# A change to a kernel

A Trainium2 kernel in raw Bass. Each change is traced through the code before it is run; then its result is given, and at the end why.

## The inputs

From the reference program:

~~~python
kernel_name = 'mk_conv_seq_d2_conv_nchw384_r2_936206'
~~~

The reference program's inputs, by name, type and shape:

~~~text
x: float32 [32, 192, 32, 32]
L0_conv_qkv_w: float32 [192, 576]
L0_conv_qkv_b: float32 [576]
L0_conv_proj_w: float32 [192, 192]
L0_conv_proj_b: float32 [192]
L0_conv_rel_bias: float32 [225, 12]
L0_conv_norm1_g: float32 [192]
L0_conv_norm1_b: float32 [192]
L0_conv_norm2_g: float32 [192]
L0_conv_norm2_b: float32 [192]
L0_conv_fc1_w: float32 [192, 768]
L0_conv_fc1_b: float32 [768]
L0_conv_fc2_w: float32 [768, 192]
L0_conv_fc2_b: float32 [192]
L1_conv_gamma1: float32 [192]
L1_conv_beta1: float32 [192]
L1_conv_w_qkv: float32 [192, 576]
L1_conv_b_qkv: float32 [576]
L1_conv_w_proj: float32 [192, 192]
L1_conv_b_proj: float32 [192]
L1_conv_gamma2: float32 [192]
L1_conv_beta2: float32 [192]
L1_conv_w_fc1: float32 [192, 768]
L1_conv_b_fc1: float32 [768]
L1_conv_w_fc2: float32 [768, 192]
L1_conv_b_fc2: float32 [192]
~~~

## The kernel

This version passes the check below. Parts that the changes do not touch are left out, as marked.

~~~python
from contextlib import ExitStack
import concourse.bass as bass
from concourse import mybir
F32 = mybir.dt.float32
F16 = mybir.dt.float16
BF16 = mybir.dt.bfloat16
ALU = mybir.AluOpType
ACT = mybir.ActivationFunctionType
AX = mybir.AxisListType
IMAGES, C, SIDE = 32, 192, 32
HEADS, HD = 12, 16
PAIRS = HEADS // 2
WS, SHIFT = 8, 4
WIN = WS * WS
TOK = 2 * WIN
TILES = SIDE * SIDE // TOK
LAYERS = 2
STEPS = LAYERS * TILES
GROUP = 4
PHASES = STEPS // GROUP
HID = 4 * C
HC = HID // 128
CB = 64
WSCALE = 64.0
UNSCALE = 1.0 / WSCALE
QSCALE = HD ** -0.5
VW = HD + 1
CREDIT = 4
FIRST, LAST = 4, 4 + STEPS
EPS = 1e-5
KINDS = 4
REGIONS = 4
def visit(n):
    layer, group = ((1, 1), (0, 1), (1, 0), (0, 0))[n // GROUP % PHASES]
    return layer, group * GROUP + n % GROUP
def visit_in_layer(n):
    layer, _ = visit(n)
    return (n + (0 if layer else GROUP)) // (2 * GROUP) * GROUP + n % GROUP
def mlp_phase(s):
    return (s - FIRST) // GROUP - 1, (s - FIRST) % GROUP
def window_pieces(t):
    i, jp = t // 2, t % 2
    rows = [(0, WS, WS * i + SHIFT)] if i < 3 else [(0, SHIFT, SIDE - SHIFT), (SHIFT, SHIFT, 0)]
    cols = [(0, 2, 0, WS, SHIFT)] if jp == 0 else [
        (0, 1, 0, WS, 2 * WS + SHIFT), (1, 1, 0, SHIFT, SIDE - SHIFT), (1, 1, SHIFT, SHIFT, 0)]
    return [(w0, nw, r0, nr, c0, nc, row, col) for r0, nr, row in rows for w0, nw, c0, nc, col in cols]
def box_pairs(t, tile_view, image_view):
    tv = tile_view.rearrange("p k (w r c) -> p k w r c", w=2, r=WS)
    iv = image_view.rearrange("p k (r c) -> p k r c", r=SIDE)
    out = []
    for w0, nw, r0, nr, c0, nc, row, col in window_pieces(t):
        if nw == 2:
            for k in range(2):
                out.append((tv[:, k, :, r0:r0 + nr, :],
                            iv[:, k, row:row + nr, col:col + 2 * WS].rearrange("p r (w c) -> p w r c", w=2)))
        else:
            out.append((tv[:, :, w0, r0:r0 + nr, c0:c0 + nc], iv[:, :, row:row + nr, col:col + nc]))
    return out
def swin_program(nc, x, layers, rel_bias, ident_in, q_mask_in, k_mask_in, out):
    H2 = C // 2
    with ExitStack() as ctx:
        def sb(name, shape, dt):
            return ctx.enter_context(nc.sbuf_tensor(name, shape, dt))
        def sem(name):
            return ctx.enter_context(nc.semaphore(name))
        banks = [ctx.enter_context(nc.psum_tensor(f"bank{i}", [128, 512], F32)) for i in range(4)]
        ps_s = ctx.enter_context(nc.psum_tensor("ps_s", [128, 2, 512], F32))
        ps_t = ctx.enter_context(nc.psum_tensor("ps_t", [128, 2, 512], F32))
        ps_tr, ps_o, ps_qk, ps_v = banks
# ... lines 70 to 73 left out
        ident16 = sb("ident16", [128, 128], F16)
        pair_ident = sb("pair_ident", [128, 128], F16)
        neg_ident = sb("neg_ident", [128, 128], BF16)
        ones_row = sb("ones_row", [1, 128], F32)
        q_mask = sb("q_mask", [128, REGIONS], F32)
        k_mask = sb("k_mask", [128, KINDS + 1, REGIONS], F32)
        rel = sb("rel", [128, WIN, HEADS], F32)
# ... lines 81 to 87 left out
        rowsum = sb("rowsum", [1, 2 * C], F32)
        w_qkv = [sb(f"w_qkv{l}", [128, 4, 3 * C], F16) for l in range(LAYERS)]
        w_proj = [sb(f"w_proj{l}", [128, 4, C], F16) for l in range(LAYERS)]
        w_fc1 = [sb(f"w_fc1{l}", [128, 4, HID], F16) for l in range(LAYERS)]
        w_fc2 = [sb(f"w_fc2{l}", [128, 2, HC, C], F16) for l in range(LAYERS)]
        row16 = sb("row16", [1, 2 * C], F16)
        b_proj = [sb(f"b_proj{l}", [128, C], F32) for l in range(LAYERS)]
        b_fc1 = [sb(f"b_fc1{l}", [128, HC], F32) for l in range(LAYERS)]
        b_fc2 = [sb(f"b_fc2{l}", [128, C], F32) for l in range(LAYERS)]
        x_img = sb("x_img", [H2, 2, SIDE * SIDE], F32)
        x_win = sb("x_win", [H2, 2, SIDE * SIDE], F32)
        y_img = sb("y_img", [H2, 2, SIDE * SIDE], F32)
        x_new = sb("x_new", [128, GROUP, C], F32)
        x_mid = sb("x_mid", [128, GROUP, C], F32)
        x_tok = sb("x_tok", [128, TILES, C], F32)
        bn6 = sb("bn6", [128, 2, 2, 6], F32)
        mv = sb("mv", [128, 2, 2, 2], F32)
        nmean = sb("nmean", [128, 2, 2], F32)
        vare = sb("vare", [128, 2, 2], F32)
# ... lines 107 to 124 left out
        ot = sb("ot", [128, 2, 3, TOK], F16)
# ... lines 126 to 130 left out
        folded = sem("folded")
        made = sem("made")
        dve_chain = sem("dve_chain")
        tables = sem("tables")
        pool_chain = sem("pool_chain")
        COUNT = {name: STEPS for name in (
            "bn1a bn1 ln1a ln1b ln1 bias1 hi1 lo1 tr1 xt_done qk_mm v_mm mask_set qk_hi qk_lo v_hi v_lo tqk q_evac "
            "k_evac s_mm max_done shift exp_done tp p_hi p_lo pv o_evac inv_done o_norm o_hi o_lo to ot_done "
            "pr resid1 bn2a bn2 ln2a ln2b ln2 bias2 hi2 lo2 tr2 ht_done fc2 resid2").split()}
        AHEAD = dict.fromkeys(COUNT, GROUP)
        COUNT |= {name: PHASES * HC for name in ("fc1", "gelu", "h_hi", "h_lo")}
        AHEAD |= {name: HC for name in ("fc1", "gelu", "h_hi", "h_lo")}
# ... lines 143 to 145 left out
        S = {name: sem(name) for name in COUNT}
# ... lines 147 to 149 left out
        def when(eng, it, name, n):
            eng.wait_ge(S[name], it * COUNT[name] + (n + 1 + AHEAD[name] + CREDIT))
        def stream(n, which):
            layer, t = visit(n)
            return x_tok[:, t, :] if layer else (x_new, x_mid)[which][:, t % GROUP, :]
        def run(eng, slot):
            for s in range(-2 * GROUP, FIRST):
                slot(0, s, lambda n: n >= -GROUP)
            with eng.Fori(0, IMAGES) as it:
                for s in range(FIRST, LAST):
                    slot(it, s, lambda n: True)
            for s in range(LAST, STEPS + GROUP + 8):
                slot(IMAGES - 1, s, lambda n: n < STEPS + GROUP)
        def v_places(n, par, w, part):
            src = ps_v[w * WIN:(w + 1) * WIN, 0:C].rearrange("p (g a d) -> p g a d", a=2, d=HD)[:, :, par]
            return src, v_blk[par * 64:par * 64 + 64, n % 2, part, :, par, w, 0:HD]
        block = ctx.enter_context(nc.Block())
        A, B = slice(CB, C), slice(0, CB)
# ... lines 168 to 171 left out
            def twice(v, a, n):
                return bass.AP(tensor=v.tensor, offset=v.offset + a, ap=[[0, 2], [n, CB], [1, n]])
            def column(v, a):
                return v[a:a + 128].rearrange("(c a) -> c a", a=1)
# ... lines 176 to 212 left out
            def next_image(it):
                sp.wait_ge(x_ordered, 2 * it + 2)
                following = (it + 1) % IMAGES
                sp.dma_start(x_img[:, :, :], x[following if isinstance(it, int) else sp.snap(following)]
                             .rearrange("(k p) h w -> p k (h w)", k=2)).then_inc(x_loaded, 16)
            def store(image):
                sp.dma_start(out[image].rearrange("(k p) h w -> p k (h w)", k=2), y_img[:, :, :])\
                    .then_inc(y_stored, 16)
# ... lines 221 to 229 left out
        W_DMAS = [7, 2, 3, 1]
        @block.tensor
        def _(pe):
# ... lines 233 to 236 left out
            for l in range(LAYERS):
                sA1, sB1 = cols[:, l, 1, 0:1], cols[0:CB, l, 1, 1:2]
                sA2, sB2 = cols[:, l, 3, 0:1], cols[0:CB, l, 3, 1:2]
                pe.wait_ge(norm_in[l], 16 * 8)
                pe.wait_ge(w_in[4 * l], 16 * W_DMAS[0])
                pe.wait_ge(made, 1 + 4 * l)
                mm(ps_qk[0:1, 0:2 * C], sA1, stage[:, 0, 0, 0:2 * C], start=True, stop=False)
                mm(ps_qk[0:1, 0:2 * C], sB1, stage[0:CB, 0, 1, 0:2 * C], start=False, stop=True)
                for j, cs in enumerate((slice(2 * C + CB, 3 * C), slice(2 * C, 2 * C + CB))):
                    m = cs.stop - cs.start
                    mm(ps_v[0:m, j:j + 1], stage[:, 0, 0, cs], sA1, start=True, stop=False)
                    last = mm(ps_v[0:m, j:j + 1], stage[0:CB, 0, 1, cs], sB1, start=False, stop=True)
                last.then_inc(folded, 1)
                pe.wait_ge(w_in[4 * l + 1], 16 * W_DMAS[1])
                pe.wait_ge(made, 2 + 4 * l)
                mm(ps_o[0:1, 0:C], vcol[:, 0:1], stage[:, 1, 0, 0:C], start=True, stop=False)
                mm(ps_o[0:1, 0:C], vcol[0:CB, 1:2], stage[0:CB, 1, 1, 0:C], start=False, stop=True).then_inc(folded, 1)
                pe.wait_ge(w_in[4 * l + 2], 16 * W_DMAS[2])
                for m in range(HC):
                    cs = slice(m * 128, (m + 1) * 128)
                    mm(ps_s[:, 0, m:m + 1], stage[:, 0, 0, cs], sA2, start=True, stop=False)
                    last = mm(ps_s[:, 0, m:m + 1], stage[0:CB, 0, 1, cs], sB2, start=False, stop=True)
                last.then_inc(folded, 1)
                pe.wait_ge(made, 3 + 4 * l)
                mm(ps_t[:, 0, 0:2 * C], ones_row[:, :], rowsum[:, :], start=True, stop=True).then_inc(folded, 1)
            pe.wait_ge(made, 1 + 4 * LAYERS)
            pe.wait_ge(tables, 1)
            def slot(it, s, live):
                def ge(name, n):
                    when(pe, it, name, n)
                def take_tr(reader, n):
                    ge(*tr_reader)
                    tr_reader[:] = [reader, n]
                def contract(dst, w, lhs_tile, n0, n1, last_block=1):
                    for i, (blk, part) in enumerate(((0, 0), (2, 0), (0, 1), (1, 2), (last_block, 3))):
                        last = mm(dst, lhs_tile(blk), w[:, part, n0:n1], start=(i == 0), stop=(i == 4))
                    return last
                def transpose3(dst16, src):
                    nc.tensor.transpose(dst16[:, 0:TOK], src[:, 0, A], ident16[:, :])
                    for part in range(2):
                        nc.tensor.transpose(dst16[part * CB:(part + 1) * CB, TOK:2 * TOK], src[:, part, B], ident16[:, :])
                    return nc.tensor.transpose(dst16[:, 2 * TOK:3 * TOK], src[:, 1, A], ident16[:, :])
                def x_transpose(n):
                    layer, t = visit(n)
                    take_tr("x_in", visit_in_layer(n))
                    if t % GROUP == 0:
                        pe.wait_ge(x_ordered, 2 * (it + (n + GROUP) // STEPS) + t // GROUP + 1)
                    for k in range(2):
                        last = nc.tensor.transpose(ps_tr[:, k * H2:(k + 1) * H2], x_win[:, k, t * TOK:(t + 1) * TOK],
                                                   ident[0:H2, 0:H2])
                    last.then_inc(S["xtr"], 1)
                def norm1_transpose(n):
                    take_tr("xt_done", n)
                    if s == FIRST:
                        ge("y_ready", -1)
                    ge("lo1", n)
                    transpose3(ps_tr16, xs[:, 0, n % 2]).then_inc(S["tr1"], 1)
                def qk_product(n):
                    layer, t = visit(n)
                    ge("resid1", n - 4)
                    ge("xt_done", n)
                    contract(ps_qk[:, 0:2 * C], w_qkv[layer], lambda b: xt[:, n % 2, b, :], 0, 2 * C,
                             last_block=3).then_inc(S["qk_mm"], 1)
                def v_product(n):
                    layer, t = visit(n)
                    if in_v is not None:
                        ge("resid2", in_v)
                    else:
                        ge("v_lo", n - 1)
                    contract(ps_v[:, 0:C], w_qkv[layer], lambda b: xt[:, n % 2, b, :], 2 * C, 3 * C)\
                        .then_inc(S["v_mm"], 1)
                def qk_transpose(n):
                    ge("p_lo", n - 2)
                    ge("qk_lo", n)
                    ge("mask_set", n)
                    for qk_half in range(2):
                        for g in range(PAIRS):
                            h = qk_half * HEADS + 2 * g
                            last = nc.tensor.transpose(ps_t16[qk_half][:, g * TOK:(g + 1) * TOK],
                                                       qk[:, n % 2, h:h + 2].rearrange("p h s d -> p (h s d)"),
                                                       ident16[:, :])
                    last.then_inc(S["tqk"], 1)
# ... lines 319 to 341 left out
                def shift_scores(n):
                    ge("max_done", n)
                    for par in range(2):
                        last = mm(ps_s[:, par, 0:PAIRS * WIN].rearrange("p (g k) -> p g k", g=PAIRS), neg_ident[:, :],
                                  smax[:, n % 2, par, :].unsqueeze(2).broadcast_to([128, PAIRS, WIN]),
                                  start=False, stop=True, skip_group_check=True)
                    last.then_inc(S["shift"], 1)
                def p_transpose(n):
                    if not live(n + 1):
                        ge("p_lo", n - 1)
                    ge("exp_done", n)
                    for g in range(PAIRS):
                        last = nc.tensor.transpose(ps_t[:, g // 3, (g % 3) * TOK:(g % 3 + 1) * TOK],
                                                   p_tok[:, n % 2, g].rearrange("p a k -> p (a k)"), ident[:, :])
                    last.then_inc(S["tp"], 1)
                def pv_product(n):
                    ge("ot_done", n - 1)
                    ge("v_lo", n)
                    ge("p_lo", n)
                    for g in range(PAIRS):
                        for i, (ps, vs) in enumerate(((0, 0), (0, 1), (1, 0))):
                            last = mm(ps_o[:, g * 4 * VW:(g + 1) * 4 * VW], pt[:, n % 2, ps, g, :],
                                      v_blk[:, n % 2, vs, g].rearrange("p a w d -> p (a w d)"),
                                      start=(i == 0), stop=(i == 2))
                    last.then_inc(S["pv"], 1)
                def o_transpose(n):
                    q, at = mlp_phase(s - 1)
                    if q >= -1 and at == 1:
                        ge("resid2", q * GROUP + 1)
                    ge("o_lo", n)
                    transpose3(ps_o16, os[:, n % 2]).then_inc(S["to"], 1)
                def projection(n):
                    layer, t = visit(n)
                    if live(n + 3):
                        ge("qk_lo", n + 3)
                    else:
                        ge("resid1", n - 1)
                    ge("ot_done", n)
                    contract(ps_qk[:, 0:C], w_proj[layer], lambda b: ot[:, n % 2, b, :], 0, C)\
                        .then_inc(S["pr"], 1)
                def norm2_transpose(n):
                    take_tr("ht_done", n)
                    ge("lo2", n)
                    transpose3(ps_tr16, xs[:, 1, n % 2]).then_inc(S["tr2"], 1)
                def hidden(m):
                    layer, _ = visit(p * GROUP)
                    u = p * HC + m
                    if m == 0:
                        ge("ht_done", p * GROUP + GROUP - 1)
                        ge("exp_done", min(s - 1, end))
                    if m >= 2:
                        ge("gelu", u - 2)
                    for i, (part, blk) in enumerate(((0, 0), (0, 2), (1, 0), (2, 1), (3, 1))):
                        last = mm(ps_s[:, u % 2, :], w_fc1[layer][:, part, m * 128:(m + 1) * 128],
                                  ht[:, p % 2, blk, :], start=(i == 0), stop=(i == 4))
                    last.then_inc(S["fc1"], 1)
                def mlp_out(n, bank):
                    layer, t = visit(n)
                    tok = slice((t % GROUP) * TOK, (t % GROUP + 1) * TOK)
                    if n % GROUP == 0:
                        ge("h_lo", p * HC + HC - 1)
                    for m in range(HC):
                        for i, (hs, ws) in enumerate(((0, 0), (0, 1), (1, 0))):
                            last = mm(bank[:, 0:C], hid16[:, hs, m, tok], w_fc2[layer][:, ws, m, :],
                                      start=(m == 0 and i == 0), stop=(m == HC - 1 and i == 2))
                    last.then_inc(S["fc2"], 1)
                def y_transpose(n):
                    layer, t = visit(n)
                    take_tr("y_ready", visit_in_layer(n))
                    ge("resid2", n)
                    for k in range(2):
                        last = nc.tensor.transpose(ps_tr[0:H2, k * TOK:(k + 1) * TOK], x_tok[:, t, k * H2:(k + 1) * H2],
                                                   ident[:, :])
                    last.then_inc(S["otr"], 1)
# ... lines 416 to 482 left out
                def ge(name, n):
                    when(act, it, name, n)
                def x_evac(n):
                    ge("xtr", visit_in_layer(n))
                    copy(stream(n, 0), ps_tr[:, 0:C], ACT.Copy).then_inc(S["x_in"], 1)
                def norm2_hi(n):
                    ge("ln2", n)
                    ge("tr2", n - 2)
                    copy(xs[:, 1, n % 2, 0, :], xn[:, 1, n % 2, :], ACT.Copy).then_inc(S["hi2"], 1)
                def xt_evac(n):
                    ge("tr1", n)
                    copy(xt[:, n % 2, 0:3].rearrange("p b t -> p (b t)"), ps_tr16[:, 0:3 * TOK], ACT.Copy)
                    copy(xt[0:CB, n % 2, 3, :], ps_tr16[0:CB, TOK:2 * TOK], ACT.Copy)\
                        .then_inc(S["xt_done"], 1)
                def ht_evac(n):
                    ge("tr2", n)
                    copy(ht[:, n // GROUP % 2, :, (n % GROUP) * TOK:(n % GROUP + 1) * TOK],
                         ps_tr16[:, 0:3 * TOK].rearrange("p (b t) -> p b t", b=3), ACT.Copy).then_inc(S["ht_done"], 1)
                def qk_hi(n):
                    ge("qk_mm", n)
                    for i, places in enumerate((slice(0, 2), slice(0, 3, 2))):
                        src = ps_qk[:, i * C:(i + 1) * C].rearrange("p (h d) -> p h d", d=HD).unsqueeze(2)
                        last = copy(qk[:, n % 2, i * HEADS:(i + 1) * HEADS, places, :],
                                    src.broadcast_to([128, HEADS, 2, HD]), ACT.Copy, scale=UNSCALE)
                    last.then_inc(S["qk_hi"], 1)
                def v_hi(n):
                    ge("v_mm", n)
                    for par in range(2):
                        for w in range(2):
                            src, dst = v_places(n, par, w, 0)
                            last = copy(dst, src, ACT.Copy, scale=UNSCALE)
                    last.then_inc(S["v_hi"], 1)
                def k_evac(n):
                    ge("tqk", n)
                    copy(kt[:, n % 2].rearrange("p g t -> p (g t)"), ps_t16[1][:, 0:PAIRS * TOK], ACT.Copy)\
                        .then_inc(S["k_evac"], 1)
                def exp(n):
                    ge("shift", n)
                    nc.scalar.activation(p_tok[:, n % 2].rearrange("p g a k -> p a g k"),
                                         ps_s[:, :, 0:PAIRS * WIN].rearrange("p a (g k) -> p a g k", g=PAIRS),
                                         ACT.Exp).then_inc(S["exp_done"], 1)
                def p_hi(n):
                    ge("tp", n)
                    copy(pt[:, n % 2, 0].rearrange("p (b g) t -> p b (g t)", b=2), ps_t[:, :, 0:3 * TOK], ACT.Copy)\
                        .then_inc(S["p_hi"], 1)
                def o_evac(n):
                    ge("pv", n)
                    for w in range(2):
                        rows = slice(w * WIN, (w + 1) * WIN)
                        src = ps_o[rows, 0:4 * PAIRS * VW].rearrange("p (h w d) -> p h w d", w=2, d=VW)[:, :, w]
                        last = copy(o_raw[rows, n % 2], src, ACT.Copy)
                    last.then_inc(S["o_evac"], 1)
                def gelu(m):
                    layer, _ = visit(p * GROUP)
                    u = p * HC + m
                    ge("fc1", u)
                    ge("h_lo", u - 2)
                    nc.scalar.activation(hid[:, u % 2, :], ps_s[:, u % 2, :], ACT.Gelu, bias=b_fc1[layer][:, m:m + 1],
                                         scale=UNSCALE).then_inc(S["gelu"], 1)
                def load_exp():
                    ge("exp_loaded", p - 1)
                    nc.scalar.activation(spare[:, :], half[0:1, :], ACT.Exp).then_inc(S["exp_loaded"], 1)
                def y_evac(n):
                    layer, t = visit(n)
                    ge("otr", visit_in_layer(n))
                    if t == 0:
                        act.wait_ge(y_stored, it * 16 + 16)
                    tile = ps_tr[0:H2, 0:2 * TOK].rearrange("p (k t) -> p k t", k=2)
                    for win, img in box_pairs(t, tile, y_img[:, :, :]):
                        last = copy(img, win, ACT.Copy)
                    last.then_inc(S["y_ready"], 1)
# ... lines 554 to 602 left out
        @block.vector
        def _(dve):
            v = nc.vector
            for name in ("bn1a", "bn1", "qk_lo", "v_lo", "q_evac", "max_done", "p_lo", "inv_done",
                         "ot_done", "resid1", "bn2a", "bn2", "lo2", "h_lo", "resid2"):
                dve.sem_inc(S[name], CREDIT)
            steps = [0]
            def link(ins):
                steps[0] += 1
                ins.then_inc(dve_chain, 1)
                dve.wait_ge(dve_chain, steps[0])
            v.memset(xt[CB:128, :, 3, :], 1.0)
            v.memset(ones_row[:, :], 1.0)
            v.memset(half[:, :], -0.5)
            v.memset(x_tok[:, :, :].rearrange("p t c -> p (t c)"), 0.0)
            v.memset(qk[:, :].rearrange("p r h s d -> p (r h s d)"), 0.0)
            link(v.memset(v_blk[:, :].rearrange("p r s g a w d -> p (r s g a w d)"), 0.0))
            for par in range(2):
                for r in range(2):
                    v.memset(v_blk[par * 64:par * 64 + 64, r, 0, :, par, :, HD:VW], 1.0)
            dve.wait_ge(const_in[0], 16)
            for w in range(2):
                v.tensor_tensor(pair_ident[:, w * WIN:(w + 1) * WIN], ident[:, 0:WIN], ident[:, WIN:TOK], ALU.add)
            link(v.tensor_copy(ident16[:, :], ident[:, :]))
            v.tensor_scalar(neg_ident[:, :], ident[:, :], -1.0, None, ALU.mult).then_inc(made, 1)
            def split(hi, lo, src):
                link(v.tensor_copy(hi, src))
                link(v.tensor_tensor(lo, src, hi, ALU.subtract))
            def make_weight(w, place, n, gain, q_cols=0):
                for ab in range(2):
                    for c0, c1, s in ((0, q_cols, WSCALE * QSCALE), (q_cols, n, WSCALE)):
                        if c1 > c0:
                            src, dst = stage[:, place, ab, c0:c1], scaled[:, ab, c0:c1]
                            if gain is None:
                                link(v.tensor_scalar(dst, src, s, None, ALU.mult))
                            else:
                                link(v.tensor_scalar(dst, src, gain[:, ab:ab + 1], s, ALU.mult, ALU.mult))
                    split(w[:, 2 * ab, 0:n], w[:, 2 * ab + 1, 0:n], scaled[:, ab, 0:n])
            for l in range(LAYERS):
                dve.wait_ge(norm_in[l], 16 * 8)
                dve.wait_ge(w_in[4 * l], 16 * W_DMAS[0])
                make_weight(w_qkv[l], 0, 3 * C, cols[:, l, 0, :], q_cols=C)
                dve.wait_ge(folded, 4 * l + 1)
                link(v.tensor_tensor(row[:, 0:2 * C], row[:, 0:2 * C], ps_qk[0:1, 0:2 * C], ALU.add))
                link(v.tensor_scalar(row[:, 0:C], row[:, 0:C], WSCALE * QSCALE, None, ALU.mult))
                link(v.tensor_scalar(row[:, C:2 * C], row[:, C:2 * C], WSCALE, None, ALU.mult))
# ... lines 649 to 652 left out
                link(v.tensor_tensor(vcol[:, 0:1], vcol[:, 0:1], ps_v[:, 0:1], ALU.add))
                v.tensor_tensor(vcol[0:CB, 1:2], vcol[0:CB, 1:2], ps_v[0:CB, 1:2], ALU.add).then_inc(made, 1)
                dve.wait_ge(w_in[4 * l + 1], 16 * W_DMAS[1])
                make_weight(w_proj[l], 1, C, None)
                dve.wait_ge(folded, 4 * l + 2)
                link(v.tensor_tensor(rowsum[:, 0:C], row[:, 3 * C:4 * C], ps_o[0:1, 0:C], ALU.add))
                v.tensor_copy(rowsum[:, C:2 * C], row[:, 4 * C:5 * C]).then_inc(made, 1)
                dve.wait_ge(w_in[4 * l + 2], 16 * W_DMAS[2])
                make_weight(w_fc1[l], 0, HID, cols[:, l, 2, :])
                dve.wait_ge(folded, 4 * l + 3)
                v.tensor_tensor(b_fc1[l][:, :], b_fc1[l][:, :], ps_s[:, 0, 0:HC], ALU.add).then_inc(made, 1)
                dve.wait_ge(w_in[4 * l + 3], 16 * W_DMAS[3])
                flat = stage[:, 1].rearrange("p a n -> p (a n)")[:, 0:HC * C]
                flat2 = scaled[:, :, :].rearrange("p a n -> p (a n)")[:, 0:HC * C]
                link(v.tensor_scalar(flat2, flat, WSCALE, None, ALU.mult))
                split(w_fc2[l][:, 0].rearrange("p m c -> p (m c)"), w_fc2[l][:, 1].rearrange("p m c -> p (m c)"), flat2)
                dve.wait_ge(folded, 4 * l + 4)
                link(v.tensor_copy(b_proj[l][:, :], ps_t[:, 0, 0:C]))
                v.tensor_copy(b_fc2[l][:, :], ps_t[:, 0, C:2 * C]).then_inc(made, 1)
            def slot(it, s, live):
                def ge(name, n):
                    when(dve, it, name, n)
                def statistics(n, which):
                    a = "12"[which]
                    layer, _ = visit(n)
                    if which == 1:
                        ge("resid1", n)
                    elif layer == 0:
                        ge("x_in", visit_in_layer(n))
                    elif n >= STEPS - GROUP or s >= FIRST:
                        ge("resid2", n - 3 * GROUP)
                    v.bn_stats(bn6[:, which, n % 2, :], stream(n, which)).then_inc(S[f"bn{a}a"], 1)
                def mean_variance(n, which):
                    a = "12"[which]
                    ge(f"bn{a}a", n)
                    ge("ln" + a, n - 2)
                    dve.nop(nofuse=True)
                    v.bn_aggr(mv[:, which, n % 2, :], bn6[:, which, n % 2, :]).then_inc(S["bn" + a], 1)
                def norm_lo(n):
                    ge("hi2", n)
                    v.tensor_tensor(xs[:, 1, n % 2, 1, :], xn[:, 1, n % 2, :], xs[:, 1, n % 2, 0, :],
                                    ALU.subtract).then_inc(S["lo2"], 1)
                def qk_lo(n):
                    ge("qk_hi", n)
                    for i, place in enumerate((2, 1)):
                        heads = slice(i * HEADS, (i + 1) * HEADS)
                        last = v.scalar_tensor_tensor(
                            out=qk[:, n % 2, heads, place, :],
                            in0=ps_qk[:, i * C:(i + 1) * C].rearrange("p (h d) -> p h d", d=HD), scalar=UNSCALE,
                            in1=qk[:, n % 2, heads, 0, :], op0=ALU.mult, op1=ALU.subtract)
                    last.then_inc(S["qk_lo"], 1)
                def v_lo(n):
                    ge("v_hi", n)
                    for par in range(2):
                        for w in range(2):
                            src, dst = v_places(n, par, w, 1)
                            last = v.scalar_tensor_tensor(out=dst, in0=src, scalar=UNSCALE,
                                                          in1=v_places(n, par, w, 0)[1],
                                                          op0=ALU.mult, op1=ALU.subtract)
                    last.then_inc(S["v_lo"], 1)
                def q_evac(n):
                    ge("tqk", n)
                    v.tensor_copy(qt[:, n % 2].rearrange("p g t -> p (g t)"), ps_t16[0][:, 0:PAIRS * TOK])\
                        .then_inc(S["q_evac"], 1)
                def row_max(n):
                    ge("s_mm", n)
                    v.tensor_reduce(smax[:, n % 2], ps_s[:, :, 0:PAIRS * WIN].rearrange("p a (g k) -> p a g k", g=PAIRS),
                                    AX.X, ALU.max).then_inc(S["max_done"], 1)
                def p_lo(n):
                    ge("p_hi", n)
                    v.tensor_tensor(pt[:, n % 2, 1].rearrange("p (b g) t -> p b (g t)", b=2), ps_t[:, :, 0:3 * TOK],
                                    pt[:, n % 2, 0].rearrange("p (b g) t -> p b (g t)", b=2), ALU.subtract)\
                        .then_inc(S["p_lo"], 1)
                def inverse_sums(n):
                    ge("o_evac", n)
                    v.reciprocal(o_inv[:, n % 2, :], o_raw[:, n % 2, :, HD]).then_inc(S["inv_done"], 1)
                def ot_evac(n):
                    ge("to", n)
                    v.tensor_copy(ot[:, n % 2].rearrange("p b t -> p (b t)"), ps_o16[:, 0:3 * TOK])\
                        .then_inc(S["ot_done"], 1)
                def residual(n, src, out, old, product, bias, done):
                    ge(product, n)
                    ge(bias, n)
                    v.scalar_tensor_tensor(out=out, in0=src, scalar=UNSCALE, in1=old,
                                           op0=ALU.mult, op1=ALU.add).then_inc(S[done], 1)
                def attention_residual(n):
                    residual(n, ps_qk[:, 0:C], stream(n, 1), stream(n, 0), "pr", "bias1", "resid1")
                def mlp_residual(n, bank):
                    residual(n, bank[:, 0:C], x_tok[:, visit(n)[1], :], stream(n, 1), "fc2", "bias2", "resid2")
                def hidden_lo(m):
                    u = p * HC + m
                    ge("gelu", u)
                    ge("h_hi", u)
                    v.tensor_tensor(hid16[:, 1, m, :], hid[:, u % 2, :], hid16[:, 0, m, :], ALU.subtract)\
                        .then_inc(S["h_lo"], 1)
                p, place = mlp_phase(s)
                mlp = p >= -1
# ... lines 750 to 758 left out
                if mlp and place == 1 and live(s + 2):
                    statistics(s + 2, 0)
                    mean_variance(s + 2, 0)
                if live(s - 4) and hid_slot:
                    norm_lo(s - 4)
                if hid_slot:
                    hidden_lo(0)
# ... lines 766 to 791 left out
                    statistics(n, which)
                for n, which in norms:
                    mean_variance(n, which)
            run(dve, slot)
        @block.gpsimd
        def _(pool):
            g_ = nc.gpsimd
            for name in ("mask_set", "ln1a", "ln1b", "ln1", "bias1", "hi1", "lo1", "o_norm", "o_hi", "o_lo", "ln2a", "ln2b", "ln2", "bias2", "h_hi"):
                pool.sem_inc(S[name], CREDIT)
            def order_tile(t):
                for win, img in box_pairs(t, x_win[:, :, t * TOK:(t + 1) * TOK], x_img[:, :, :]):
                    last = g_.tensor_scalar(win, img, 1.0, 0.0, ALU.mult, ALU.add)
                if t % GROUP == GROUP - 1:
                    last.then_inc(x_ordered, 1)
            ORDERED = {4: (0, 1), 5: (2, 3), 12: (4, 5, 6), 13: (7,)}
            def order_tiles(it, s):
                if ORDERED[s][0] % GROUP == 0:
                    when(pool, it, "xtr", ORDERED[s][0] + GROUP - 1)
                if s == FIRST:
                    pool.wait_ge(x_loaded, it * 16 + 32)
                pool.nop(nofuse=True)
                for t in ORDERED[s]:
                    order_tile(t)
# ... lines 815 to 817 left out
            steps = [0]
            def link(ins):
                steps[0] += 1
                ins.then_inc(pool_chain, 1)
                pool.wait_ge(pool_chain, steps[0])
# ... lines 823 to 830 left out
            pool.wait_ge(const_in[1], 2 * 16)
            pool.wait_ge(made, 1)
            for r in range(2):
                last = g_.tensor_scalar(qk[:, r, 0:HEADS, 3, 0:REGIONS],
                                        q_mask[:, :].unsqueeze(1).broadcast_to([128, HEADS, REGIONS]),
                                        1.0, 0.0, ALU.mult, ALU.add)
            last.then_inc(tables, 1)
            pool.wait_ge(made, 1 + 4 * LAYERS)
            def slot(it, s, live):
                def ge(name, n):
                    when(pool, it, name, n)
                def set_mask(n):
                    layer, t = visit(n)
                    kind = 2 * (t // 2 == 3) + t % 2 if layer == 0 else KINDS
                    ge("tqk", n - 2)
                    pool.nop(nofuse=True)
                    g_.tensor_scalar(qk[:, n % 2, HEADS:2 * HEADS, 3, 0:REGIONS],
                                     k_mask[:, kind, :].unsqueeze(1).broadcast_to([128, HEADS, REGIONS]),
                                     1.0, 0.0, ALU.mult, ALU.add).then_inc(S["mask_set"], 1)
                def scale(n, which):
                    a, r = "12"[which], n % 2
                    ge("bn" + a, n)
                    pool.nop(nofuse=True)
                    g_.tensor_scalar(nmean[:, which, r:r + 1], mv[:, which, r, 0:1], -1.0, 0.0, ALU.mult, ALU.add)
                    g_.tensor_scalar(vare[:, which, r:r + 1], mv[:, which, r, 1:2], EPS, 1.0, ALU.add, ALU.mult)\
                        .then_inc(S[f"ln{a}a"], 1)
                    ge(f"ln{a}a", n)
                    g_.tensor_tensor(rstd[:, which, r:r + 1], vare[:, which, r:r + 1], half[:, :], ALU.pow)\
                        .then_inc(S[f"ln{a}b"], 1)
                def apply(n, which):
                    a, r = "12"[which], n % 2
                    ge(f"ln{a}b", n)
                    ge("lo" + a, n - 2)
                    pool.nop(nofuse=True)
                    g_.tensor_scalar(xn[:, which, r, :], stream(n, which), nmean[:, which, r:r + 1],
                                     rstd[:, which, r:r + 1], ALU.add, ALU.mult).then_inc(S["ln" + a], 1)
                    if which == 0:
                        ge("tr1", n - 2)
                        pool.nop(nofuse=True)
                        g_.tensor_scalar(xs[:, 0, r, 0, :], stream(n, 0), nmean[:, 0, r:r + 1], rstd[:, 0, r:r + 1],
                                         ALU.add, ALU.mult).then_inc(S["hi1"], 1)
                def add_bias(n, which):
                    bias = (b_proj, b_fc2)[which][visit(n)[0]]
                    g_.tensor_tensor(stream(n, which), stream(n, which), bias[:, :], ALU.add)\
                        .then_inc(S["bias" + "12"[which]], 1)
                def o_norm(n):
                    ge("inv_done", n)
                    for dst, done in ((o_tok[:, n % 2, :], "o_norm"), (os[:, n % 2, 0, :], "o_hi")):
                        g_.tensor_tensor(dst.rearrange("p (h d) -> p h d", d=HD), o_raw[:, n % 2, :, 0:HD],
                                         o_inv[:, n % 2, :].unsqueeze(2).broadcast_to([128, HEADS, HD]), ALU.mult)\
                            .then_inc(S[done], 1)
                def o_lo(n):
                    ge("o_hi", n)
                    g_.tensor_tensor(os[:, n % 2, 1, :], o_tok[:, n % 2, :], os[:, n % 2, 0, :], ALU.subtract)\
                        .then_inc(S["o_lo"], 1)
                def norm1_lo(n):
                    ge("hi1", n)
                    g_.tensor_tensor(xs[:, 0, n % 2, 1, :], xn[:, 0, n % 2, :], xs[:, 0, n % 2, 0, :],
                                     ALU.subtract).then_inc(S["lo1"], 1)
                def hidden_hi(m):
                    u = p * HC + m
                    ge("gelu", u)
                    pool.nop(nofuse=True)
                    g_.tensor_scalar(hid16[:, 0, m, :], hid[:, u % 2, :], 1.0, 0.0, ALU.mult, ALU.add)\
                        .then_inc(S["h_hi"], 1)
                p, place = mlp_phase(s)
                hid_slot = p >= -1 and place == 0
                if live(s + 1):
                    set_mask(s + 1)
                if live(s - 4):
                    scale(s - 4, 1)
                    apply(s - 4, 1)
                    add_bias(s - 4, 1)
                if hid_slot:
                    hidden_hi(0)
                    hidden_hi(1)
# ... lines 907 to 910 left out
                    if live(s + 2):
                        apply(s + 2, 0)
                    hidden_hi(4)
                    if live(s + 2):
                        add_bias(s + 2, 0)
                    hidden_hi(5)
                elif live(s + 2):
                    scale(s + 2, 0)
                    apply(s + 2, 0)
                    add_bias(s + 2, 0)
                if live(s - 2):
                    o_norm(s - 2)
                if live(s + 2):
# ... lines 924 to 929 left out
_BLOCKS = [
# ... lines 931 to 937 left out
def _constants(np):
# ... lines 939 to 941 left out
    q_mask[np.arange(TOK), np.tile(2 * (r >= SHIFT) + (c >= SHIFT), 2)] = 1.0
# ... lines 943 to 953 left out
def kernel(**inputs):
# ... lines 955 to 962 left out
    for name, a in given.items():
        a = _np.ascontiguousarray(a)
        arrays[f"in_{name}_dram"] = a
        args[name] = nc.dram_tensor(f"in_{name}_dram", a.shape, _mybir.dt.from_np(a.dtype), kind="ExternalInput").ap()
    out = nc.dram_tensor("out_0_dram", (IMAGES, C, SIDE, SIDE), _mybir.dt.float32, kind="ExternalOutput").ap()
# ... lines 968 to 973 left out
~~~

## The check

Each version is built for the chip and then run in the instruction-level simulator with its race detector on. The run must end, and the outputs must be finite and agree with the reference within bounds. A version can fail by a data race, a semaphore race, a deadlock, NaN or inf, wrong values, a read of memory that it has not written, or a refusal by the build. The simulator fills memory that was never written with NaN and refuses most reads of bytes that still belong to an earlier tile.

## Change 1, to the kernel above

~~~diff
--- before.py
+++ after.py
@@ -74,7 +74,7 @@
         ident16 = sb("ident16", [128, 128], F16)
         pair_ident = sb("pair_ident", [128, 128], F16)
         neg_ident = sb("neg_ident", [128, 128], BF16)
-        ones_row = sb("ones_row", [1, 128], F32)
+        bias_ones = sb("bias_ones", [128, TOK], F16)
         q_mask = sb("q_mask", [128, REGIONS], F32)
         k_mask = sb("k_mask", [128, KINDS + 1, REGIONS], F32)
         rel = sb("rel", [128, WIN, HEADS], F32)
@@ -91,9 +91,8 @@
         w_fc1 = [sb(f"w_fc1{l}", [128, 4, HID], F16) for l in range(LAYERS)]
         w_fc2 = [sb(f"w_fc2{l}", [128, 2, HC, C], F16) for l in range(LAYERS)]
         row16 = sb("row16", [1, 2 * C], F16)
-        b_proj = [sb(f"b_proj{l}", [128, C], F32) for l in range(LAYERS)]
+        b_out = [sb(f"b_out{l}", [128, 2, C], F16) for l in range(LAYERS)]
         b_fc1 = [sb(f"b_fc1{l}", [128, HC], F32) for l in range(LAYERS)]
-        b_fc2 = [sb(f"b_fc2{l}", [128, C], F32) for l in range(LAYERS)]
         x_img = sb("x_img", [H2, 2, SIDE * SIDE], F32)
         x_win = sb("x_win", [H2, 2, SIDE * SIDE], F32)
         y_img = sb("y_img", [H2, 2, SIDE * SIDE], F32)
@@ -134,9 +133,9 @@
         tables = sem("tables")
         pool_chain = sem("pool_chain")
         COUNT = {name: STEPS for name in (
-            "bn1a bn1 ln1a ln1b ln1 bias1 hi1 lo1 tr1 xt_done qk_mm v_mm mask_set qk_hi qk_lo v_hi v_lo tqk q_evac "
+            "bn1a bn1b bn1 ln1b ln1 hi1 lo1 tr1 xt_done qk_mm v_mm mask_set qk_hi qk_lo v_hi v_lo tqk q_evac "
             "k_evac s_mm max_done shift exp_done tp p_hi p_lo pv o_evac inv_done o_norm o_hi o_lo to ot_done "
-            "pr resid1 bn2a bn2 ln2a ln2b ln2 bias2 hi2 lo2 tr2 ht_done fc2 resid2").split()}
+            "pr resid1 bn2a bn2b bn2 ln2b ln2 hi2 lo2 tr2 ht_done fc2 resid2").split()}
         AHEAD = dict.fromkeys(COUNT, GROUP)
         COUNT |= {name: PHASES * HC for name in ("fc1", "gelu", "h_hi", "h_lo")}
         AHEAD |= {name: HC for name in ("fc1", "gelu", "h_hi", "h_lo")}
@@ -257,8 +256,6 @@
                     mm(ps_s[:, 0, m:m + 1], stage[:, 0, 0, cs], sA2, start=True, stop=False)
                     last = mm(ps_s[:, 0, m:m + 1], stage[0:CB, 0, 1, cs], sB2, start=False, stop=True)
                 last.then_inc(folded, 1)
-                pe.wait_ge(made, 3 + 4 * l)
-                mm(ps_t[:, 0, 0:2 * C], ones_row[:, :], rowsum[:, :], start=True, stop=True).then_inc(folded, 1)
             pe.wait_ge(made, 1 + 4 * LAYERS)
             pe.wait_ge(tables, 1)
             def slot(it, s, live):
@@ -267,9 +264,11 @@
                 def take_tr(reader, n):
                     ge(*tr_reader)
                     tr_reader[:] = [reader, n]
-                def contract(dst, w, lhs_tile, n0, n1, last_block=1):
+                def contract(dst, w, lhs_tile, n0, n1, last_block=1, bias=None):
+                    if bias is not None:
+                        mm(dst, bias_ones[:, :], bias, start=True, stop=False)
                     for i, (blk, part) in enumerate(((0, 0), (2, 0), (0, 1), (1, 2), (last_block, 3))):
-                        last = mm(dst, lhs_tile(blk), w[:, part, n0:n1], start=(i == 0), stop=(i == 4))
+                        last = mm(dst, lhs_tile(blk), w[:, part, n0:n1], start=(i == 0 and bias is None), stop=(i == 4))
                     return last
                 def transpose3(dst16, src):
                     nc.tensor.transpose(dst16[:, 0:TOK], src[:, 0, A], ident16[:, :])
@@ -377,7 +376,7 @@
                     else:
                         ge("resid1", n - 1)
                     ge("ot_done", n)
-                    contract(ps_qk[:, 0:C], w_proj[layer], lambda b: ot[:, n % 2, b, :], 0, C)\
+                    contract(ps_qk[:, 0:C], w_proj[layer], lambda b: ot[:, n % 2, b, :], 0, C, bias=b_out[layer][:, 0, :])\
                         .then_inc(S["pr"], 1)
                 def norm2_transpose(n):
                     take_tr("ht_done", n)
@@ -400,10 +399,11 @@
                     tok = slice((t % GROUP) * TOK, (t % GROUP + 1) * TOK)
                     if n % GROUP == 0:
                         ge("h_lo", p * HC + HC - 1)
+                    mm(bank[:, 0:C], bias_ones[:, :], b_out[layer][:, 1, :], start=True, stop=False)
                     for m in range(HC):
                         for i, (hs, ws) in enumerate(((0, 0), (0, 1), (1, 0))):
                             last = mm(bank[:, 0:C], hid16[:, hs, m, tok], w_fc2[layer][:, ws, m, :],
-                                      start=(m == 0 and i == 0), stop=(m == HC - 1 and i == 2))
+                                      start=False, stop=(m == HC - 1 and i == 2))
                     last.then_inc(S["fc2"], 1)
                 def y_transpose(n):
                     layer, t = visit(n)
@@ -603,8 +603,8 @@
         @block.vector
         def _(dve):
             v = nc.vector
-            for name in ("bn1a", "bn1", "qk_lo", "v_lo", "q_evac", "max_done", "p_lo", "inv_done",
-                         "ot_done", "resid1", "bn2a", "bn2", "lo2", "h_lo", "resid2"):
+            for name in ("bn1a", "bn1b", "bn1", "qk_lo", "v_lo", "q_evac", "max_done", "p_lo", "inv_done",
+                         "ot_done", "resid1", "bn2a", "bn2b", "bn2", "lo2", "h_lo", "resid2"):
                 dve.sem_inc(S[name], CREDIT)
             steps = [0]
             def link(ins):
@@ -612,7 +612,11 @@
                 ins.then_inc(dve_chain, 1)
                 dve.wait_ge(dve_chain, steps[0])
             v.memset(xt[CB:128, :, 3, :], 1.0)
-            v.memset(ones_row[:, :], 1.0)
+            link(v.memset(bias_ones[:, :], 0.0))
+            for p0 in (0, 32):
+                v.memset(bias_ones[p0:p0 + 1, :], 1.0)
+            for l in range(LAYERS):
+                v.memset(b_out[l][:, :, :].rearrange("p a c -> p (a c)"), 0.0)
             v.memset(half[:, :], -0.5)
             v.memset(x_tok[:, :, :].rearrange("p t c -> p (t c)"), 0.0)
             v.memset(qk[:, :].rearrange("p r h s d -> p (r h s d)"), 0.0)
@@ -642,7 +646,7 @@
                 dve.wait_ge(norm_in[l], 16 * 8)
                 dve.wait_ge(w_in[4 * l], 16 * W_DMAS[0])
                 make_weight(w_qkv[l], 0, 3 * C, cols[:, l, 0, :], q_cols=C)
-                dve.wait_ge(folded, 4 * l + 1)
+                dve.wait_ge(folded, 3 * l + 1)
                 link(v.tensor_tensor(row[:, 0:2 * C], row[:, 0:2 * C], ps_qk[0:1, 0:2 * C], ALU.add))
                 link(v.tensor_scalar(row[:, 0:C], row[:, 0:C], WSCALE * QSCALE, None, ALU.mult))
                 link(v.tensor_scalar(row[:, C:2 * C], row[:, C:2 * C], WSCALE, None, ALU.mult))
@@ -654,21 +658,23 @@
                 v.tensor_tensor(vcol[0:CB, 1:2], vcol[0:CB, 1:2], ps_v[0:CB, 1:2], ALU.add).then_inc(made, 1)
                 dve.wait_ge(w_in[4 * l + 1], 16 * W_DMAS[1])
                 make_weight(w_proj[l], 1, C, None)
-                dve.wait_ge(folded, 4 * l + 2)
+                dve.wait_ge(folded, 3 * l + 2)
                 link(v.tensor_tensor(rowsum[:, 0:C], row[:, 3 * C:4 * C], ps_o[0:1, 0:C], ALU.add))
                 v.tensor_copy(rowsum[:, C:2 * C], row[:, 4 * C:5 * C]).then_inc(made, 1)
                 dve.wait_ge(w_in[4 * l + 2], 16 * W_DMAS[2])
                 make_weight(w_fc1[l], 0, HID, cols[:, l, 2, :])
-                dve.wait_ge(folded, 4 * l + 3)
+                dve.wait_ge(folded, 3 * l + 3)
                 v.tensor_tensor(b_fc1[l][:, :], b_fc1[l][:, :], ps_s[:, 0, 0:HC], ALU.add).then_inc(made, 1)
                 dve.wait_ge(w_in[4 * l + 3], 16 * W_DMAS[3])
                 flat = stage[:, 1].rearrange("p a n -> p (a n)")[:, 0:HC * C]
                 flat2 = scaled[:, :, :].rearrange("p a n -> p (a n)")[:, 0:HC * C]
                 link(v.tensor_scalar(flat2, flat, WSCALE, None, ALU.mult))
                 split(w_fc2[l][:, 0].rearrange("p m c -> p (m c)"), w_fc2[l][:, 1].rearrange("p m c -> p (m c)"), flat2)
-                dve.wait_ge(folded, 4 * l + 4)
-                link(v.tensor_copy(b_proj[l][:, :], ps_t[:, 0, 0:C]))
-                v.tensor_copy(b_fc2[l][:, :], ps_t[:, 0, C:2 * C]).then_inc(made, 1)
+                link(v.tensor_scalar(rowsum[:, :], rowsum[:, :], WSCALE, None, ALU.mult))
+                link(v.tensor_copy(row16[:, :], rowsum[:, :]))
+                link(v.tensor_copy(b_out[l][0:1, :, :].rearrange("p a c -> p (a c)"), row16[:, :]))
+                v.tensor_tensor(b_out[l][32:33, :, :].rearrange("p a c -> p (a c)"), rowsum[:, :], row16[:, :],
+                                ALU.subtract).then_inc(made, 1)
             def slot(it, s, live):
                 def ge(name, n):
                     when(dve, it, name, n)
@@ -685,9 +691,15 @@
                 def mean_variance(n, which):
                     a = "12"[which]
                     ge(f"bn{a}a", n)
+                    v.bn_aggr(mv[:, which, n % 2, :], bn6[:, which, n % 2, :]).then_inc(S[f"bn{a}b"], 1)
+                def centre(n, which):
+                    a, r = "12"[which], n % 2
+                    ge(f"bn{a}b", n)
                     ge("ln" + a, n - 2)
                     dve.nop(nofuse=True)
-                    v.bn_aggr(mv[:, which, n % 2, :], bn6[:, which, n % 2, :]).then_inc(S["bn" + a], 1)
+                    v.tensor_scalar(nmean[:, which, r:r + 1], mv[:, which, r, 0:1], -1.0, None, ALU.mult)
+                    v.tensor_scalar(vare[:, which, r:r + 1], mv[:, which, r, 1:2], EPS, None, ALU.add)\
+                        .then_inc(S["bn" + a], 1)
                 def norm_lo(n):
                     ge("hi2", n)
                     v.tensor_tensor(xs[:, 1, n % 2, 1, :], xn[:, 1, n % 2, :], xs[:, 1, n % 2, 0, :],
@@ -730,15 +742,14 @@
                     ge("to", n)
                     v.tensor_copy(ot[:, n % 2].rearrange("p b t -> p (b t)"), ps_o16[:, 0:3 * TOK])\
                         .then_inc(S["ot_done"], 1)
-                def residual(n, src, out, old, product, bias, done):
+                def residual(n, src, out, old, product, done):
                     ge(product, n)
-                    ge(bias, n)
                     v.scalar_tensor_tensor(out=out, in0=src, scalar=UNSCALE, in1=old,
                                            op0=ALU.mult, op1=ALU.add).then_inc(S[done], 1)
                 def attention_residual(n):
-                    residual(n, ps_qk[:, 0:C], stream(n, 1), stream(n, 0), "pr", "bias1", "resid1")
+                    residual(n, ps_qk[:, 0:C], stream(n, 1), stream(n, 0), "pr", "resid1")
                 def mlp_residual(n, bank):
-                    residual(n, bank[:, 0:C], x_tok[:, visit(n)[1], :], stream(n, 1), "fc2", "bias2", "resid2")
+                    residual(n, bank[:, 0:C], x_tok[:, visit(n)[1], :], stream(n, 1), "fc2", "resid2")
                 def hidden_lo(m):
                     u = p * HC + m
                     ge("gelu", u)
@@ -759,6 +770,7 @@
                 if mlp and place == 1 and live(s + 2):
                     statistics(s + 2, 0)
                     mean_variance(s + 2, 0)
+                    centre(s + 2, 0)
                 if live(s - 4) and hid_slot:
                     norm_lo(s - 4)
                 if hid_slot:
@@ -792,11 +804,13 @@
                     statistics(n, which)
                 for n, which in norms:
                     mean_variance(n, which)
+                for n, which in norms:
+                    centre(n, which)
             run(dve, slot)
         @block.gpsimd
         def _(pool):
             g_ = nc.gpsimd
-            for name in ("mask_set", "ln1a", "ln1b", "ln1", "bias1", "hi1", "lo1", "o_norm", "o_hi", "o_lo", "ln2a", "ln2b", "ln2", "bias2", "h_hi"):
+            for name in ("mask_set", "ln1b", "ln1", "hi1", "lo1", "o_norm", "o_hi", "o_lo", "ln2b", "ln2", "h_hi"):
                 pool.sem_inc(S[name], CREDIT)
             def order_tile(t):
                 for win, img in box_pairs(t, x_win[:, :, t * TOK:(t + 1) * TOK], x_img[:, :, :]):
@@ -851,10 +865,6 @@
                     a, r = "12"[which], n % 2
                     ge("bn" + a, n)
                     pool.nop(nofuse=True)
-                    g_.tensor_scalar(nmean[:, which, r:r + 1], mv[:, which, r, 0:1], -1.0, 0.0, ALU.mult, ALU.add)
-                    g_.tensor_scalar(vare[:, which, r:r + 1], mv[:, which, r, 1:2], EPS, 1.0, ALU.add, ALU.mult)\
-                        .then_inc(S[f"ln{a}a"], 1)
-                    ge(f"ln{a}a", n)
                     g_.tensor_tensor(rstd[:, which, r:r + 1], vare[:, which, r:r + 1], half[:, :], ALU.pow)\
                         .then_inc(S[f"ln{a}b"], 1)
                 def apply(n, which):
@@ -869,10 +879,6 @@
                         pool.nop(nofuse=True)
                         g_.tensor_scalar(xs[:, 0, r, 0, :], stream(n, 0), nmean[:, 0, r:r + 1], rstd[:, 0, r:r + 1],
                                          ALU.add, ALU.mult).then_inc(S["hi1"], 1)
-                def add_bias(n, which):
-                    bias = (b_proj, b_fc2)[which][visit(n)[0]]
-                    g_.tensor_tensor(stream(n, which), stream(n, which), bias[:, :], ALU.add)\
-                        .then_inc(S["bias" + "12"[which]], 1)
                 def o_norm(n):
                     ge("inv_done", n)
                     for dst, done in ((o_tok[:, n % 2, :], "o_norm"), (os[:, n % 2, 0, :], "o_hi")):
@@ -900,7 +906,6 @@
                 if live(s - 4):
                     scale(s - 4, 1)
                     apply(s - 4, 1)
-                    add_bias(s - 4, 1)
                 if hid_slot:
                     hidden_hi(0)
                     hidden_hi(1)
@@ -911,13 +916,10 @@
                     if live(s + 2):
                         apply(s + 2, 0)
                     hidden_hi(4)
-                    if live(s + 2):
-                        add_bias(s + 2, 0)
                     hidden_hi(5)
                 elif live(s + 2):
                     scale(s + 2, 0)
                     apply(s + 2, 0)
-                    add_bias(s + 2, 0)
                 if live(s - 2):
                     o_norm(s - 2)
                 if live(s + 2):
~~~

### Trace

1. Hunks in order.
- `ones_row` becomes `bias_ones [128,128]` F16.
- `b_proj`, `b_fc2` become `b_out[l] [128,2,C]` F16.
- Semaphores `ln1a, ln2a, bias1, bias2` go; `bn1b, bn2b` come.
- PE setup loses its `made` 3+4l wait and the `ps_t` product.
- `contract` and `mlp_out` gain a leading bias matmul into `ps_qk` or `bank`.
- DVE credits change, new memsets appear, `folded` thresholds become 3l+k, and `rowsum` is split through `row16` into partitions 0 and 32 of `b_out`.
- `mean_variance` raises `bn?b`; new `centre` writes `nmean` and `vare`.
- `residual` loses its bias wait. Pool loses the `nmean`/`vare` writes and `add_bias`.

2. Space: per partition, `ones_row` took 512 B and `bias_ones` takes 256 B. The old output biases took 4×768 B and the new ones take 2×768 B. The total shrinks.

3. Setup counts. PE raises `folded` after the qkv, proj and fc1 folds: 1,2,3, then 4,5,6. DVE waits for 3l+1, 3l+2, 3l+3, which match. `made` is 1 at first and gains four per layer (`vcol`, `rowsum`, `b_fc1`, the `b_out` subtraction), so it ends at 9 = `1 + 4 * LAYERS`. Does removing the PE wait for 3+4l let layer 1 overwrite PSUM that DVE still reads? PE first waits for `made` 5, after every layer 0 PSUM read. The SP lines that reload `stage` are left out, so their waits cannot be checked.

4. Who writes the new operands? `link(v.memset(bias_ones, 0.0))` completes, then rows 0 and 32 get 1.0. `b_out` is zeroed over all 128 partitions, before the linked `v_blk` memset. The rows filled later follow several linked instructions on VectorE's FIFO. PE's wait for `made` 9 covers them. No row is left as NaN.

5. The subtraction reads `rowsum` and `row16`, both at partition 0, and writes partition 32. The two SBUF inputs share a quadrant, so the mixed-quadrant input hazard in the Trainium skill's VectorE page does not arise; a different output quadrant only makes an instruction held. The input `row16` is linked, as is the scaled `rowsum`. The unlinked `tensor_copy(rowsum[:, C:2 * C], ...)` is separated from the scaling by the many links of `make_weight`.

6. Values. `rowsum` is bias × 64, split as hi = fp16, lo = remainder. The product of `bias_ones` and `b_out` is 1·hi + 1·lo in every output row, and `scalar=UNSCALE` brings it back. Index 0 holds columns 0:C (projection) and index 1 holds C:2C (fc2), as used. The old form added the bias to `old` after normalisation; the sum is the same.

7. Accumulation. In `contract` the bias matmul has `start=True, stop=False`, and the five others have start False because `bias is None` is false. In `mlp_out` all 18 others have `start=False`. The first covers all 128 partitions and C=192 columns, so each later write adds onto its own bits. Callers without bias keep `start=(i == 0)`. The bias matmul stands after `ge("ot_done", n)` and the bank waits, and after `ge("h_lo", ...)`, where the old first matmul stood. Output is 768 B, within one bank.

8. Does dropping `ge(bias, n)` expose Pool's reads of the stream? In layer 1, `attention_residual(n)` overwrites `x_tok[:, t]`, which `apply(n, 0)` reads twice, up to `hi1(n)`. The residual waits for `pr(n)`, and its chain runs back through `ot_done`, pv, scores, `xt_done(n)`, `tr1(n)`, `lo1(n)`, `hi1(n)`. The read is finished. For `mlp_residual`, `fc2` goes back through `h_lo`, fc1, `ht_done`, `tr2`, `lo2`, `hi2` to `ln2(n)`, after the only Pool read.

9. Statistics chain. `mean_variance(n)` no longer waits for `ln(n-2)`. Its target `mv` is now read only by DVE's own `centre(n-2)`, which is issued before `statistics(n)`, whose increment `bn?a(n)` `mean_variance(n)` still waits for. `centre` waits for `bn?b(n)`, so the read-after-write is guarded. For n=-4 it waits for `ln` at -6+1+4+4=3 against a credit of 4; for n=-2 it waits for 5, given by n=-4. A middle n needs only the item two slots before. No cycle forms. Pool's `scale` waits for `bn`, raised by the second instruction of `centre`, after the `nmean` write in the same FIFO.

10. `vare[r]` is read by Pool's pow, before `ln?(n-2)`, so the wait closes it. `nmean[0, r]` is harder: Pool reads it once for `ln1` and again for `hi1`, while `centre(n, 0)` waits only for `ln1(n-2)`. Pool formerly wrote it itself. Can DVE overwrite it during `hi1(n-2)`?

11. With n = s+2 in slot s, the late read is `hi1(s)`. `qk_lo(s)` waits for `qk_hi(s)`, then `qk_mm(s)`, `xt_done(s)`, `lo1(s)` and `hi1(s)`. So the question is whether DVE passes `qk_lo(s)` before `centre(s+2, 0)`. Pool sets the mask for s+1 in slot s; `projection(n)` waits for `qk_lo(n+3)`; `qk_product(n)` waits for `resid1(n-4)`; `p_transpose(n)` relies on `qk_transpose(n+1)` having gone before. Together these place the qk work for s+1 in slot s, so `qk_lo(s)` falls in slot s-1. That precedes even the early `centre(s+2, 0)` at `place == 1`. The DVE call order itself is left out, so this closure is strong inference rather than a quoted call.

12. For `which == 1`, `apply` reads `nmean` once, before `ln2`; `centre` waits for `ln2(n-2)`. `rstd` remains written and read by Pool on its own partitions. Each printed `mean_variance` has a matching `centre`. Credits: `bn1b` and `bn2b` are in the DVE list, and the removed names are gone from every printed list.

13. Weighing: bias arithmetic, PSUM flags, setup counts and removed waits all close. The riskiest access is the DVE write of `nmean[:, 0, r]` against Pool's second read; `qk_lo(s)` through `ge("lo1", n)` in `norm1_transpose` and `ge("hi1", n)` in `norm1_lo` orders it. The likeliest failure, if any, would be a data race there. The forecast is a pass.

Verdict before the run: it passes the check (chance of passing: 77 in 100).

### Result

The version failed with a data race.

~~~text
RaceCondition: Single-core race (core 0)
WRITE(nmean) without proper synchronization with prior op READ(nmean) which is Pool instruction #101, but this WRITE is only synchronized with Pool instructions through #100.
Prior Instruction I-6475 :  PL TensorScalarPtr out=[dt.float16@xs_set:[[1536, 128], [1, 192]]] in=[dt.float32@x_new_set:[[768, 128], [1, 192]], dt.float32@nmean_set:[[4, 128], [1, 1]], dt.float32@rstd_set:[[4, 128], [1, 1]]] op0=AluOpType.add reverse0=False op1=AluOpType.mult reverse1=False apply_transpose=False is_tensor_scalar_addr=False is_scalar_tensor_tensor=False is_tensor_tensor_scan=False negate_second_output=False  update:S[hi1]++1
Current Instruction I-5107 : DVE TensorScalarPtr out=[dt.float32@nmean_set:[[4, 128], [1, 1]]] in=[dt.float32@mv_set:[[8, 128], [1, 1]], -1] op0=AluOpType.mult reverse0=False op1=AluOpType.bypass reverse1=False apply_transpose=False is_tensor_scalar_addr=False is_scalar_tensor_tensor=False is_tensor_tensor_scan=False negate_second_output=False 
~~~

## Trying a fix

The message sets VectorE's write of `nmean` in `centre` against Pool instruction #101, the `xs` write that raises `hi1` and reads `nmean` and `rstd`. The write is synchronized only through Pool #100. In `apply(n, 0)`, Pool raises `ln1`, then waits for `tr1(n - 2)` and reads `nmean[:, 0, r]` again. `centre(n, 0)` writes the slot of n-2 after waiting only for `ln1(n-2)`, so it can run before that second read. Change 1 set this off by moving the write from Pool's own queue to `centre`. Step 10 asked about this; step 11's closure through `qk_lo` is refuted. The repair has to wait for `hi1(n-2)` when `which` is 0. Statistic 1 is read once, before `ln2`, so `ln2` still serves there.

~~~diff
--- before.py
+++ after.py
@@ -696,5 +696,5 @@
                     a, r = "12"[which], n % 2
                     ge(f"bn{a}b", n)
-                    ge("ln" + a, n - 2)
+                    ge("ln2" if which else "hi1", n - 2)
                     dve.nop(nofuse=True)
                     v.tensor_scalar(nmean[:, which, r:r + 1], mv[:, which, r, 0:1], -1.0, None, ALU.mult)
~~~

`hi1(n-2)` follows both `nmean` reads, the pow's `vare` read and `ln1(n-2)` in Pool's order, so it replaces the `ln1` wait. It has the same credit and one increment per n; the first two waits need 3 and 4 against a credit of 4. The new dependency is on `tr1(n-4)`, likely issued well before this point, so a deadlock is unlikely. Another fault hidden behind the first race is the larger risk. Chance of passing: 88 in 100.

The patched version passed the check.

The run confirms that waiting for `hi1(n-2)` closes the reported race and that no fault hidden behind it shows in the simulator; the patched version was not run on a chip. The patch cures the fault and keeps the whole change. It gives up the possible overlap of `centre(n, 0)` with Pool's second read. "Likely issued well before this point" rested on left-out lines.

## Why change 1 failed

The rule comes from the code: a semaphore covers only the instructions up to the one that raises it. For `which == 0` the wait in `centre` was one reader short.

In the kernel before the change, Pool wrote `nmean` itself, after its own wait `ge("hi1", n)` in `norm1_lo` had covered the second read of the item two before, so `ln1` never had to protect it.

A chip could be harmed: Pool raises `ln1` before its second read, and in between DVE, an independent engine, may replace the mean, which gives a wrong `xs` high part. Not run.

The trace in hindsight. Step 10 asked exactly the right question, "Can DVE overwrite it during `hi1(n-2)`?" Step 11 then closed it by assumption: "so `qk_lo(s)` falls in slot s-1", from `set_mask(s + 1)` on Pool and from waits on PE. None of these fixes where DVE has waited when it reaches `centre`. In at least one trip DVE had met no wait covering `hi1`. The operand `x_new_set` fits a layer 0 tile, but the trip is not printed.

The printed code did show that no line of `mean_variance` or `centre` waits on anything of Pool's later than `ln1`. That should have stood as a likely race.

Step 13 repeated the closure: the chain through `norm1_lo` and `norm1_transpose` is real, but it protects only if DVE has already waited at its end. The counts in step 9 (3 and 5) are right. Step 12's closure for `which == 1` agrees with the patched version, which keeps `ln2`.

To carry over. When a write moves from the engine that reads a buffer to another engine, list every read of that buffer and check that the new writer waits, directly or through a chain of waits that stands before it in its own queue, until the last of them is done. Do not rest the order on a longer chain whose place in the writer's queue is not shown.
